# A change to a kernel

A Trainium2 kernel in Tile for eight cores. Each change is traced through the code before it is run; then its result is given, and at the end why.

## The inputs

From the reference program:

~~~python
kernel_name = 'mk_vit_tower_cls_d1_tok_img1024_r4_a092cb'
~~~

The reference program's inputs, by name, type and shape, before any split over the cores:

~~~text
x: bfloat16 [16, 3, 96, 96]
cls_tok: bfloat16 [1, 1, 256]
L0_tok_W: bfloat16 [256, 768]
L0_tok_b: bfloat16 [256]
L0_tok_cls_token: bfloat16 [1, 1, 256]
L0_tok_pos_embed: bfloat16 [1, 37, 256]
L0_attn_w_q: bfloat16 [16, 256, 64]
L0_attn_w_k: bfloat16 [16, 256, 64]
L0_attn_w_v: bfloat16 [16, 256, 64]
L0_attn_w_o: bfloat16 [1024, 256]
L0_ffn_Wr: bfloat16 [256, 8]
L0_ffn_br: bfloat16 [8]
L0_ffn_W1: bfloat16 [8, 256, 1024]
L0_ffn_b1: bfloat16 [8, 1024]
L0_ffn_W2: bfloat16 [8, 1024, 256]
L0_ffn_b2: bfloat16 [8, 256]
~~~

## The kernel

This version passes the check below.

~~~python
import numpy as np
import ml_dtypes
import concourse.bass as bass
from concourse import mybir
from concourse.engine_type import EngineType
from concourse.kernels.custom_comms.operand import DstId, remote_transfer
from concourse.masks import make_identity
from concourse.libnrt import PhysicalAddress, get_dma_mask_from_physical, logical_to_physical_core_id
BF = mybir.dt.bfloat16
F32 = mybir.dt.float32
ALU = mybir.AluOpType
ACTF = mybir.ActivationFunctionType
AX = mybir.AxisListType
NT = 76
PARTS = [slice(0, 38), slice(38, 76)]
GROUPS = [list(range(8))]
def input_shard_spec():
    return {
        "x": (("core_a", "core_b", "hbm"), None, None, None),
        "L0_ffn_W1": (("core_b", "hbm"), None, None),
        "L0_ffn_W2": (("core_b", "hbm"), None, None),
        "L0_ffn_b1": (("core_b", "hbm"), None),
    }
def _tables():
    sel = np.zeros((40, 128), np.float32)
    for b in range(2):
        for t in range(38):
            c = b * 38 + t
            if t == 0:
                sel[39, c] = 1.0
            elif t == 1:
                sel[0, c] = 1.0
                sel[38, c] = 1.0
            else:
                sel[t - 1, c] = 1.0
                sel[37, c] = 1.0
    par = np.zeros((8, 128, 36), np.float32)
    for r in range(8):
        for k in range(4):
            for c in range(8):
                par[r, :, 8 * k + c] = c < (r ^ k)
        par[r, :, 32 + r % 4] = 1
    return sel.astype(ml_dtypes.bfloat16), par.reshape(8 * 128, 36)
def _phys(arm, r):
    return logical_to_physical_core_id(arm.logical - arm.logical % 8 + r, arm.node_id_4)
def _engines(arm, s, d):
    return get_dma_mask_from_physical(_phys(arm, s), _phys(arm, d))
def _send(cc, arm, r, dst, src, sem):
    pa = PhysicalAddress.from_phys(_phys(arm, r))
    cc.remote_dma(dst, src, remote_sem=sem, pid=pa.pnc, routing_id=pa.rid,
                  dma_engine_mask=_engines(arm, arm.logical % 8, r))
def _send_quad(cc, arm, dsts, srcs, sem):
    r = arm.logical % 8
    pas = [PhysicalAddress.from_phys(_phys(arm, r ^ k)) for k in range(1, 4)]
    masks = [_engines(arm, r, r ^ k) for k in range(1, 4)]
    if len(srcs) == 1 and masks[0] == masks[1] == masks[2]:
        cc.remote_dma_fused([remote_transfer(dst_ids=[DstId(rid=pa.rid, pnc=pa.pnc) for pa in pas],
                                             dma_engine_mask=masks[0], remote_sem=sem.sem, src=srcs[0], dsts=dsts)])
    else:
        for k in range(3):
            _send(cc, arm, r ^ (k + 1), dsts[k], srcs[k % len(srcs)], sem)
    return sum(bin(_engines(arm, r ^ k, r)).count("1") for k in range(1, 4))
def kernel(tc, ins, outs):
    nc = tc.nc
    pid = nc.gpsimd.partition_id()
    sel_np, par_np = _tables()
    sel_d = nc.inline_tensor(sel_np, name="sel_tab")
    par_d = nc.inline_tensor(par_np, name="par_tab")
    x, W = ins["x"], ins["L0_tok_W"]
    W1, W2 = ins["L0_ffn_W1"], ins["L0_ffn_W2"]
    V_, S_, G_, T_ = nc.vector, nc.scalar, nc.gpsimd, nc.tensor
    POOL = [mybir.EngineType.Pool]
    with tc.sbuf_pool(name="sb", bufs=1) as P, tc.psum_pool(name="pb", bufs=8) as PB, tc.manual_schedule():
        def bank(shape, dt=F32, name="bk"):
            return PB.tile(shape, dt, name=name, tag="b")
        wpad = P.tile([128, 512], BF, name="wpad")
        V_.memset(wpad[:], 0.0)
        X = P.tile([36, 16, 6, 16], BF, name="X")
        nc.sync.dma_start(out=X[:].rearrange("q p j w -> q (p j w)"),
                          in_=x[:, :, :, :].rearrange("b c (i p) w -> (b c i) (p w)", p=16))
        WT = P.tile([128, 6, 256], BF, name="WT")
        S_.preload_act_table_set("abs_reciprocal_sqrt_and_small")
        S_.dma_start_transpose(out=WT[:], in_=W[:, :])
        ptab = P.tile([40, 256], BF, name="ptab")
        ident = P.tile([128, 128], BF, name="ident")
        G_.dma_start(out=ptab[38:39], in_=ins["L0_tok_cls_token"][0])
        G_.dma_start(out=ptab[39:40], in_=ins["cls_tok"][0])
        G_.dma_start(out=ptab[37:38], in_=ins["L0_tok_b"][:].unsqueeze(0))
        make_identity(nc, ident[:])
        par = P.tile([128, 36], F32, name="par")
        G_.dma_start(out=par[:], in_=par_d[bass.ds(pid * 128, 128), :])
        sel0 = P.tile([40, 128], BF, name="sel0")
        nc.sync.dma_start(out=ptab[0:37], in_=ins["L0_tok_pos_embed"][0])
        nc.sync.dma_start(out=sel0[:], in_=sel_d[:, :])
        wqs, wks = [P.tile([128, 8, 4, 64], BF, name=f"w{nm}s") for nm in "qk"]
        for t, nm in ((wqs, "q"), (wks, "k")):
            src = ins["L0_attn_w_" + nm].rearrange("(x i) (p j) k -> x p i (j k)", x=2, j=4)
            for xx in range(2):
                nc.sync.dma_start(out=t[xx * 64:xx * 64 + 64].rearrange("p i j k -> p i (j k)"), in_=src[xx])
        wv = P.tile([128, 8, 4, 64], BF, name="wv")
        src = ins["L0_attn_w_v"].rearrange("(i x) (p j) k -> x p i (j k)", x=2, j=4)
        for xx in range(2):
            nc.sync.dma_start(out=wv[xx * 64:xx * 64 + 64].rearrange("p i j k -> p i (j k)"), in_=src[xx])
        Wr = P.tile([128, 2, 8], BF, name="Wr")
        nc.sync.dma_start(out=Wr[:], in_=ins["L0_ffn_Wr"].rearrange("(j p) e -> p j e", j=2))
        b1r = P.tile([16, 128], BF, name="b1r")
        nc.sync.dma_start(out=b1r[:], in_=ins["L0_ffn_b1"].rearrange("e (h p) -> (e h) p", p=128))
        br = P.tile([128, 8], BF, name="br")
        V_.memset(br[:], 0.0)
        nc.sync.dma_start(out=br[0:1], in_=ins["L0_ffn_br"][:].unsqueeze(0))
        wo = P.tile([128, 8, 256], BF, name="wo")
        nc.sync.dma_start(out=wo[:], in_=ins["L0_attn_w_o"].rearrange("(i p) d -> p i d", p=128))
        w1s, w2s = [], []
        for e in range(2):
            w1 = P.tile([128, 2, 1024], BF, name=f"w1_{e}")
            nc.sync.dma_start(out=w1[:], in_=W1[e].rearrange("(j p) h -> p j h", j=2))
            w1s.append(w1)
        for e in range(2):
            w2 = P.tile([128, 8, 256], BF, name=f"w2_{e}")
            nc.sync.dma_start(out=w2[:], in_=W2[e].rearrange("(c p) d -> p c d", p=128))
            w2s.append(w2)
        b2 = P.tile([128, 256], BF, name="b2")
        xT = P.tile([128, 2, 3, 128], BF, name="xT")
        V_.memset(xT[:], 0.0)
        eps = P.tile([128, 1], F32, name="eps")
        V_.memset(eps[:], 1e-5)
        ones = P.tile([128, 128], BF, name="ones")
        V_.memset(ones[:], 1.0)
        yT4 = P.tile([128, 4, 2, 64], BF, name="yT4")
        V_.memset(yT4[:], 0.0)
        QT = [P.tile([128, 4, 2, 64], BF, name=f"QT{ch}") for ch in range(2)]
        pes = [P.tile([128, 4, 2, 64], BF, name=f"pe{ch}") for ch in range(2)]
        yp = P.tile([128, 3, 2, NT], BF, name="yp")
        rall = P.tile([128, 8, 8], F32, name="rall")
        rp = P.tile([128, 3, 16], F32, name="rp")
        sl = P.tile([128, 8], F32, name="sl")
        pin = P.tile([128, 3, 2, NT], BF, name="pin")
        fin = P.tile([NT, 8, 256], BF, name="fin")
        rt = P.tile([128, 16], F32, name="rt")
        G_.memset(rt[:], 0.0)
        for t in pes:
            G_.memset(t[:], 0.0)
        ups = P.tile([128, 128], BF, name="ups")
        mk = P.tile([128, 4], BF, name="mk")
        Go = P.tile([128, 128], BF, name="Go")
        spread = P.tile([16, 4, 32], BF, name="spread")
        def warm(n, cols=512):
            junk = bank([128, 512], name="junk")
            for _ in range(n):
                T_.matmul(junk[:, 0:cols], wpad[:, 0:128], wpad[:, 0:cols], start=True, stop=True)
        warm(5)
        xf = []
        for h in range(2):
            Xp = P.tile([36, 6, 8, 16], BF, name=f"Xp{h}")
            V_.tensor_copy(Xp[:], X[:, 8 * h:8 * h + 8].rearrange("q p j w -> q j p w"))
            xf.append(Xp[:].rearrange("q j p w -> q j (p w)"))
        xps = [bank([128, 6, 36], BF, "xps") for _ in range(2)]
        for h in range(2):
            for j in range(6):
                T_.transpose(xps[h][:, j], xf[h][:, j], ident[:36, :36])
            for b in range(2):
                o = xT[:, h, :, b * 38 + 2:b * 38 + 38].rearrange("p c (i j) -> p c i j", j=6)
                i_ = xps[h][:, :, b * 18:b * 18 + 18].rearrange("p j (c i) -> p c i j", c=3)
                (V_.tensor_copy if h == 0 else S_.copy)(o, i_)
        hps = bank([128, 256], name="hps")
        st1 = P.tile([128, 6], F32, name="st1")
        V_.memset(fin[:], 0.0)
        V_.memset(b2[:], 0.0)
        nc.sync.dma_start(out=b2[0:8], in_=ins["L0_ffn_b2"][:])
        V_.memset(sl[:], 0.0)
        V_.memset(Go[:], 0.0)
        V_.memset(spread[:], 0.0)
        V_.tensor_copy(spread[:, :, 0:4], ident[:16, 0:16].rearrange("p (k q) -> p k q", q=4))
        with nc.allow_low_precision("ones and zeros"):
            V_.tensor_reduce(mk[:], ident[:].rearrange("p (k q) -> p q k", q=32)[:, 0:4], AX.X, ALU.add)
        for t in QT:
            S_.copy(t[:].rearrange("p i b t -> p (i b t)"), wpad[:])
        warm(1, 384)
        warm(1, 512)
        for m in range(6):
            T_.matmul(hps[:], xT[:, m % 2, m // 2], WT[:, m], start=(m == 0), stop=False)
        T_.matmul(hps[:], sel0[:], ptab[:], start=False, stop=True)
        def ln_apply(src, st, dst, nm, mid=lambda: None, view=lambda t: t):
            V_.bn_stats(st[:NT], src)
            ag = P.tile([128, 2], F32, name="ag" + nm)
            V_.bn_aggr(ag[:NT], st[:NT])
            rs = P.tile([128, 1], F32, name="rs" + nm)
            S_.activation(rs[:NT], ag[:NT, 1:2], ACTF.Abs_reciprocal_sqrt, bias=eps[:NT])
            mid()
            V_.tensor_scalar(dst, view(src), ag[:NT, 0:1], rs[:NT], ALU.subtract, ALU.mult)
            return ag, rs
        wq, wk = [[P.tile([128, 8, 64], BF, name=f"w{nm}{j}") for j in range(4)] for nm in "qk"]
        for j in range(3):
            G_.tensor_copy(wq[j][:], wqs[:, :, j])
        ybf = P.tile([128, 4, 64], BF, name="ybf")
        ag1, rs = ln_apply(hps[:NT], st1, ybf[:NT].rearrange("t j p -> t p j"), "1",
                           mid=lambda: V_.tensor_copy(wq[3][:], wqs[:, :, 3]),
                           view=lambda t: t.rearrange("t (p j) -> t p j", j=4))
        S_.preload_act_table_set("exp_and_others")
        warm(13, 256)
        yps = bank([128, 4, NT], BF, "yps")
        for j in range(4):
            for r in (slice(0, 64), slice(64, 128)):
                T_.transpose(yps[r, j], ybf[:NT, j], ident[:NT, :NT])
        warm(2, 256)
        r1 = P.tile([128, 2], F32, name="r1")
        V_.tensor_scalar(r1[:NT, 0:1], rs[:NT], 1.0, None, ALU.add)
        V_.tensor_scalar(r1[:NT, 1:2], ag1[:NT, 0:1], rs[:NT], -1.0, ALU.mult, ALU.mult)
        V_.tensor_copy(yT4[:, :, :, 0:38], yps[:].rearrange("p j (b t) -> p j b t", b=2))
        for j in range(4):
            (V_ if j < 3 else G_).tensor_copy(wk[j][:], wks[:, :, j])
        hy = P.tile([128, 256], F32, name="hy")
        S_.activation(hy[:NT], hps[:NT], ACTF.Identity, scale=r1[:NT, 0:1], bias=r1[:NT, 1:2])
        hyb = P.tile([128, 256], BF, name="hyb")
        G_.tensor_copy(hyb[:NT], hy[:NT])
        hyl = P.tile([128, 256], BF, name="hyl")
        G_.tensor_tensor(hyl[:NT], hy[:NT], hyb[:NT], ALU.subtract)
        G_.memset(ups[:], 1.0)
        G_.affine_select(out=ups[:], in_=ups[:], compare_op=ALU.is_gt, fill=0.0, base=0, pattern=[[1, 128]],
                         channel_multiplier=-1)
        with tc.collective(replica_groups=GROUPS, shared_outs=[yp[:], rall[:], rp[:], pin[:], fin[:]], sems=6) as cc:
            s_y, s_ra, s_rp, s_pin, *s_fin = cc.sems
            KT = [P.tile([128, 4, 2, 38], BF, name=f"KT{ch}") for ch in range(2)]
            HALF = (slice(0, 64), slice(64, 128))
            def qk(w, dst, cps, parts):
                n = 8 // parts
                for h in range(parts):
                    ps = [bank([128, n, 38], name="qk") for _ in range(2)]
                    for i in range(h * n // 2, (h + 1) * n // 2):
                        for j in range(4):
                            for c, r in enumerate(HALF):
                                T_.matmul(ps[c][:, 2 * i - h * n:2 * i - h * n + 2],
                                          w[j][r, 2 * i:2 * i + 2].rearrange("p h k -> p (h k)"),
                                          yT4[r, j, :, 0:38], start=(j == 0), stop=(j == 3))
                    for c in range(2):
                        cps[c](dst[c][:].rearrange("p i b t -> p (i b) t")[:, h * n:(h + 1) * n, 0:38], ps[c][:])
            def scores(dst, ch, stop):
                for ii in range(4):
                    for b in range(2):
                        for r in HALF:
                            T_.matmul(dst[r, ii * 2 + b], QT[ch][r, ii, b], KT[ch][r, ii, b],
                                      start=(ii == 0 and b == 0), stop=(stop and ii == 3 and b == 1))
            nmx = []
            def row_max(ch):
                sps = bank([128, 8, 38], name="sps")
                scores(sps, ch, True)
                mx = P.tile([128, 8], BF, name=f"mx{ch}")
                with nc.allow_low_precision("row maximum as the softmax shift"):
                    V_.tensor_reduce(mx[:], sps[:], AX.X, ALU.max, negate=True)
                nmx.append(mx)
            qk(wq, QT, (S_.copy, V_.tensor_copy), 1)
            qk(wk, KT, (S_.copy, V_.tensor_copy), 2)
            psv = [bank([128, 512], name="psv") for _ in range(2)]
            def vmm(js):
                for j in js:
                    for xx, r in enumerate(HALF):
                        T_.matmul(psv[xx][:], yT4[r, j].rearrange("p b t -> p (b t)"), wv[r, :, j],
                                  start=(j == 0), stop=(j == 3))
            pus = [P.tile([128, 8, 38], BF, name=f"pu{ch}") for ch in range(2)]
            spss = {}
            def scores2(ch):
                spss[ch] = bank([128, 8, 38], name="sps2")
                scores(spss[ch], ch, False)
            def fold(ch):
                T_.matmul(spss[ch][:], ident[:], nmx[ch][:].unsqueeze(2).to_broadcast([128, 8, 38]), start=False, stop=True)
                S_.activation(pus[ch][:], spss[ch][:], ACTF.Exp, scale=0.125)
            Vs = [[P.tile([128, 256], BF, name=f"Vs{ch}{xx}") for xx in range(2)] for ch in range(2)]
            def v_copy(ch, xx):
                S_.copy(Vs[ch][xx][:], psv[xx][:, ch * 256:ch * 256 + 256])
            vmm((0,))
            junk = bank([128, 512], name="junk")
            T_.matmul(junk[0:64, 0:38], wpad[0:64, 0:64], wpad[0:64, 0:38], start=True, stop=True)
            row_max(0)
            row_max(1)
            scores2(0)
            scores2(1)
            fold(0)
            fold(1)
            vmm((1, 2, 3))
            for ch in range(2):
                for xx in range(2):
                    v_copy(ch, xx)
            sm = P.tile([128, 2, 8], F32, name="sm")
            rsm = P.tile([128, 2, 8], F32, name="rsm")
            for ch in range(2):
                V_.tensor_reduce(sm[:, ch], pus[ch][:], AX.X, ALU.add)
            for ch in range(2):
                V_.reciprocal(rsm[:, ch], sm[:, ch])
            for eng, ch, h in ((V_, 0, slice(0, 8)), (G_, 1, slice(4, 8)), (V_, 1, slice(0, 4))):
                eng.tensor_tensor(pes[ch][:].rearrange("p i b t -> p (i b) t")[:, h, 0:38], pus[ch][:, h],
                                  rsm[:, ch, h].unsqueeze(2).to_broadcast([128, h.stop - h.start, 38]), ALU.mult)
            zT = [P.tile([128, 4, 2, 38], BF, name=f"zT{ch}") for ch in range(2)]
            ops = bank([128, 256], name="ops")
            for k, t in enumerate((hyb, hyl)):
                T_.matmul(ops[:NT], ident[:NT, :NT], t[:NT], start=(k == 0), stop=False)
            b1p = bank([128, 128], name="b1p")
            T_.matmul(b1p[:], spread[:].rearrange("p k q -> p (k q)"), b1r[:], start=True, stop=True)
            b1 = P.tile([128, 128], BF, name="b1")
            S_.copy(b1[:], b1p[:])
            b1tp = bank([128, 16], BF, name="b1tp")
            T_.transpose(b1tp[:], b1r[:], ident[:16, :16])
            b1T = P.tile([128, 16], F32, name="b1T")
            S_.copy(b1T[:], b1tp[:])
            warm(3, 256)
            PT = []
            for ch in range(2):
                PT.append(P.tile([128, 4, 128], BF, name=f"PT{ch}"))
                for h in range(2):
                    pps = bank([128, 2, 128], BF, "pps")
                    for ii in range(2):
                        T_.transpose(pps[:, ii], pes[ch][:, 2 * h + ii].rearrange("p b t -> p (b t)"), ident[:])
                    (V_.tensor_copy if h == 0 else S_.copy)(PT[ch][:, 2 * h:2 * h + 2], pps[:])
            junk = bank([128, 512], name="junk")
            T_.matmul(junk[0:64, 0:38], wpad[0:38, 0:64], wpad[0:38, 0:38], start=True, stop=True)
            for ch in range(2):
                zp = [bank([128, 4, 38], name="zps") for _ in range(2)]
                for ii in range(4):
                    for d in range(2):
                        for xx, r in enumerate(HALF):
                            b = xx ^ d
                            T_.matmul(zp[b][r, ii], Vs[ch][xx][b * 64:b * 64 + 38, ii * 64:ii * 64 + 64],
                                      PT[ch][b * 64:b * 64 + 38, ii, xx * 64:xx * 64 + 38], start=True, stop=True)
                for b in range(2):
                    (S_.copy if b == 0 else V_.tensor_copy)(zT[ch][:, :, b], zp[b][:])
            warm(1, 64)
            S_.preload_act_table_set("abs_reciprocal_sqrt_and_small")
            for ch in range(2):
                for ii in range(4):
                    i = ch * 4 + ii
                    T_.matmul(ops[:NT, :256], zT[ch][:, ii].rearrange("p b t -> p (b t)"), wo[:, i],
                              start=False, stop=(i == 7))
            own = [[bank([128, 4, NT], name="w1o") for _ in range(2)] for _ in range(2)]
            rows = [[slice(32 * (2 * e + c), 32 * (2 * e + c) + 4) for c in range(2)] for e in range(2)]
            ly = bank([128, 512], name="ly")
            lps = ly[:, 0:8]
            y2ps = ly[:, 256:256 + NT].bitcast(BF).rearrange("p (j t) -> p j t", j=2)
            for e in range(2):
                for c in range(2):
                    T_.matmul(own[e][c][:], b1[rows[e][c]], mk[rows[e][c]].unsqueeze(2).to_broadcast([4, 4, NT]),
                              start=True, stop=False)
            par_ps = {}
            for c in range(2):
                par_ps[c] = bank([128, 2, 3, NT], name="w1p")
                T_.matmul(par_ps[c][:].rearrange("p q k t -> p q (k t)"), b1[rows[1][c]],
                          mk[rows[1][c], 0:2].unsqueeze(2).to_broadcast([4, 2, 3 * NT]), start=True, stop=False)
            for _ in range(8):
                T_.matmul(ly[:, 0:256], wpad[:, 0:128], wpad[:, 0:256], start=True, stop=True)
            st2 = P.tile([128, 6], F32, name="st2")
            y2b = P.tile([128, 256], BF, name="y2b")
            ln_apply(ops[:NT], st2, y2b[:NT], "2")
            S_.preload_act_table_set("gelu_and_others")
            for j in range(2):
                T_.transpose(y2ps[:, j], y2b[:NT, j * 128:(j + 1) * 128], ident[:NT, :NT])
            y2T = P.tile([128, 2, NT], BF, name="y2T")
            V_.tensor_copy(y2T[:], y2ps[:])
            for arm in tc.SwitchCoreId(POOL):
                n = _send_quad(cc, arm, [yp[:, k].rearrange("p j t -> p (j t)") for k in range(3)],
                               [y2T[:].rearrange("p j t -> p (j t)")], s_y)
                cc.wait_inc(s_y, n, acquire=[yp[:]])
            for j in range(2):
                T_.matmul(lps[:NT], y2T[:, j], Wr[:, j], start=(j == 0), stop=False)
            T_.matmul(lps[:NT], ones[:, :NT], br[:], start=False, stop=True)
            top = P.tile([128, 8], F32, name="top")
            V_.max(top[:NT], lps[:NT])
            V_.tensor_scalar(sl[:NT], lps[:NT], top[:NT, 1:2], None, ALU.is_ge)
            inc = cc.remote_dma_broadcast_einops(rall[:], sl[:], remote_sem=s_ra, repeat="R p f -> S p R f")
            cc.wait_inc(s_ra, inc, acquire=[rall[:]])
            fst = P.tile([128, 8], F32, name="fst")
            V_.tensor_scalar(fst[:NT], lps[:NT], top[:NT, 0:1], None, ALU.is_ge)
            dv = P.tile([128, 1], F32, name="dv")
            V_.tensor_tensor(dv[:NT], top[:NT, 0:1], top[:NT, 1:2], ALU.subtract)
            th = P.tile([128, 1], F32, name="th")
            S_.activation(th[:NT], dv[:NT], ACTF.Tanh, scale=0.5)
            V_.tensor_copy(rt[:NT, 0:8], sl[:NT])
            g2 = P.tile([128, 1], F32, name="g2")
            V_.tensor_scalar(g2[:NT], th[:NT], -0.5, 0.5, ALU.mult, ALU.add)
            gb = P.tile([128, 8], F32, name="gb")
            V_.tensor_scalar(gb[:NT], sl[:NT], g2[:NT], None, ALU.mult)
            V_.scalar_tensor_tensor(rt[:NT, 8:16], fst[:NT], th[:NT], gb[:NT], ALU.mult, ALU.add)
            for arm in tc.SwitchCoreId(POOL):
                n = _send_quad(cc, arm, [rp[:, k] for k in range(3)], [rt[:]], s_rp)
                cc.wait_inc(s_rp, n, acquire=[rp[:]])
            hown = [P.tile([128, 8, NT], BF, name=f"ho{e}") for e in range(2)]
            for e in range(2):
                for c in range(2):
                    for q in range(4):
                        hc = 4 * c + q
                        for j in range(2):
                            T_.matmul(own[e][c][:, q], w1s[e][:, j, hc * 128:(hc + 1) * 128], y2T[:, j],
                                      start=False, stop=(q == 3 and j == 1))
                    if (e, c) != (1, 1):
                        S_.activation(hown[e][:, 4 * c:4 * c + 4], own[e][c][:], ACTF.Gelu)
            hpar = [[P.tile([128, 4, 3, NT], BF, name=f"hp{e}{u}") for u in range(2)] for e in range(2)]
            def w1_bank(u, e, c, mid=lambda: None):
                early = (u, e) == (0, 1)
                ps = par_ps[c] if early else bank([128, 2, 3, NT], name="w1p")
                for q in range(2):
                    hc = 4 * c + 2 * u + q
                    for j in range(2):
                        T_.matmul(ps[:, q], w1s[e][:, j, hc * 128:(hc + 1) * 128], yp[:, :, j],
                                  start=(not early and j == 0), stop=(j == 1 and (not early or q == 1)))
                    if q == 0:
                        mid()
                if early:
                    S_.activation(hpar[e][u][:, 2 * c:2 * c + 2], ps[:], ACTF.Gelu)
                else:
                    for q in range(2):
                        hc = 8 * e + 4 * c + 2 * u + q
                        S_.activation(hpar[e][u][:, 2 * c + q], ps[:, q], ACTF.Gelu, bias=b1T[:, hc:hc + 1])
            S2 = P.tile([128, 4, 8], BF, name="S2")
            G4 = P.tile([128, 4, 4, 2], F32, name="G4")
            mine = par[:NT, 32:36].unsqueeze(1).unsqueeze(3)
            def gates_in(ks, src):
                V_.tensor_tensor(G4[:NT, ks], src[:, :, 8:16].rearrange("p k (j e) -> p k j e", e=2),
                                 mine.to_broadcast([NT, ks.stop - ks.start, 4, 2]), ALU.mult)
            V_.tensor_copy(S2[:NT, 0:1], rt[:NT, 0:8].unsqueeze(1))
            gates_in(slice(0, 1), rt[:NT].unsqueeze(1))
            pre = P.tile([128, 4, 8, 8], F32, name="pre")
            V_.tensor_tensor(pre[:NT], rall[:NT].rearrange("p k e -> p e k").unsqueeze(1).to_broadcast([NT, 4, 8, 8]),
                             par[:NT, 0:32].rearrange("p (a k) -> p a k", k=8).unsqueeze(2).to_broadcast([NT, 4, 8, 8]),
                             ALU.mult)
            bg = P.tile([128, 4, 8], BF, name="bg")
            with nc.allow_low_precision("integers up to 7"):
                V_.tensor_reduce(bg[:NT].rearrange("p a e -> p (a e)"), pre[:NT].rearrange("p a e k -> p (a e) k"),
                                 AX.X, ALU.add)
            V_.tensor_copy(S2[:NT, 1:4], rp[:NT, :, 0:8])
            gates_in(slice(1, 4), rp[:NT])
            h2 = P.tile([128, 256], F32, name="h2")
            V_.tensor_copy(h2[:NT], ops[:NT])
            h2b = P.tile([128, 256], BF, name="h2b")
            G_.tensor_copy(h2b[:NT], h2[:NT])
            h2l = P.tile([128, 256], BF, name="h2l")
            G_.tensor_tensor(h2l[:NT], h2[:NT], h2b[:NT], ALU.subtract)
            w1_bank(0, 0, 0)
            w1_bank(0, 0, 1)
            w1_bank(0, 1, 0)
            w1_bank(0, 1, 1)
            rk = bank([128, 4, 8], name="rk")
            T_.matmul(rk[:NT], ups[:NT, :NT], S2[:NT], start=True, stop=False)
            T_.matmul(rk[:NT], ones[:NT, :NT], bg[:NT], start=False, stop=True)
            G5 = P.tile([128, 4, 4, 2], F32, name="G5")
            V_.scalar_tensor_tensor(G5[:NT].rearrange("p k j e -> p (k j e)"), rk[:NT].rearrange("p k e -> p (k e)"), 152.0,
                                    G4[:NT].rearrange("p k j e -> p (k j e)"), ALU.is_lt, ALU.mult)
            Gs = P.tile([128, 4, 2], BF, name="Gs")
            with nc.allow_low_precision("one nonzero term"):
                V_.tensor_reduce(Gs[:NT], G5[:NT].rearrange("p k j e -> p k e j"), AX.X, ALU.add)
            V_.scalar_tensor_tensor(Go[:NT, 0:8], rk[:NT, 0], 152.0, rt[:NT, 8:16], ALU.is_lt, ALU.mult)
            w1_bank(1, 0, 0)
            gpss = []
            Gb = [P.tile([128, 4, NT], BF, name=f"Gb{e}") for e in range(2)]
            def gates_out():
                for e in range(2):
                    gps = bank([128, 4, NT], name="gps")
                    for k in (1, 2, 3, 0):
                        T_.matmul(gps[:, k], Gs[:NT, k, e:e + 1].to_broadcast([NT, 128]), ident[:NT, :NT],
                                  start=True, stop=True)
                    gpss.append(gps)
            w1_bank(1, 0, 1, gates_out)
            w1_bank(1, 1, 0)
            w1_bank(1, 1, 1)
            S_.activation(hown[1][:, 4:8], own[1][1][:], ACTF.Gelu)
            hgp = [[P.tile([128, 4, 3, NT], BF, name=f"hgp{e}{u}") for u in range(2)] for e in range(2)]
            hgo = [P.tile([128, 8, NT], BF, name=f"hgo{e}") for e in range(2)]
            def scale_par(e, u):
                V_.tensor_tensor(hgp[e][u][:].rearrange("p c k t -> p c (k t)"),
                                 hpar[e][u][:].rearrange("p c k t -> p c (k t)"),
                                 Gb[e][:, 1:4].rearrange("p k t -> p (k t)").unsqueeze(1).to_broadcast([128, 4, 3 * NT]),
                                 ALU.mult)
            def scale_own(e):
                V_.tensor_tensor(hgo[e][:], hown[e][:], Gb[e][:, 0].unsqueeze(1).to_broadcast([128, 8, NT]), ALU.mult)
            V_.tensor_copy(Gb[0][:, 1:4], gpss[0][:, 1:4])
            scale_par(0, 0)
            V_.tensor_copy(Gb[1][:, 1:4], gpss[1][:, 1:4])
            scale_par(1, 0)
            scale_par(0, 1)
            scale_par(1, 1)
            for e in range(2):
                V_.tensor_copy(Gb[e][:, 0], gpss[e][:, 0])
            scale_own(0)
            scale_own(1)
            acc = [bank([128, 2, NT], name="acc") for _ in range(3)]
            pout = [P.tile([128, 2, NT], BF, name=f"pout{k}") for k in range(3)]
            def w2_part(u, e, k):
                for d in range(2):
                    for q in range(4):
                        hc = 4 * (q // 2) + 2 * u + q % 2
                        T_.matmul(acc[k][:, d], w2s[e][:, hc, d * 128:(d + 1) * 128], hgp[e][u][:, q, k],
                                  start=(u == 0 and e == 0 and d == 0 and q == 0),
                                  stop=(u == 1 and e == 1 and d == 1 and q == 3))
            for k in range(3):
                w2_part(0, 0, k)
            gtp = bank([128, NT], BF, "gtp")
            T_.transpose(gtp[:], Go[:NT], ident[:NT, :NT])
            gT = P.tile([128, NT], BF, name="gT")
            V_.tensor_copy(gT[:], gtp[:])
            for k in range(3):
                w2_part(0, 1, k)
            for k in range(3):
                for e in range(2):
                    w2_part(1, e, k)
                S_.copy(pout[k][:], acc[k][:])
            for arm in tc.SwitchCoreId(POOL):
                n = _send_quad(cc, arm, [pin[:, k].rearrange("p j t -> p (j t)") for k in range(3)],
                               [pout[k][:].rearrange("p j t -> p (j t)") for k in range(3)], s_pin)
                cc.wait_inc(s_pin, n, acquire=[pin[:]])
            acc = [bank([128, NT], name="acco") for _ in range(2)]
            pto = [P.tile([128, NT], BF, name=f"pto{d}") for d in range(2)]
            tot = [bank([128, 128], name="tot") for _ in range(2)]
            for d in range(2):
                for e in range(2):
                    for hc in range(8):
                        T_.matmul(acc[d][:], w2s[e][:, hc, d * 128:(d + 1) * 128], hgo[e][:, hc],
                                  start=(e == 0 and hc == 0), stop=(e == 1 and hc == 7))
                (S_.copy if d == 0 else V_.tensor_copy)(pto[d][:], acc[d][:])
            res = P.tile([128, 256], BF, name="res")
            DS = (slice(0, 128), slice(128, 256))
            def tot_add(d, lhsT, rhs, **flags):
                T_.matmul(tot[d][:NT], lhsT, rhs, start=flags.get("start", False), stop=flags.get("stop", False))
            for d in range(2):
                tot_add(d, gT[:], b2[:, DS[d]], start=True)
                if d == 0:
                    tot_add(d, pto[d][:], ident[:])
                else:
                    for t in (h2b, h2l):
                        tot_add(d, ident[:NT, :NT], t[:NT, DS[d]])
                for k in range(2):
                    tot_add(d, pin[:, k, d], ident[:])
            tot_add(1, pto[1][:], ident[:])
            for d in range(2):
                tot_add(d, pin[:, 2, d], ident[:], stop=True)
            V_.tensor_tensor(res[:NT, DS[0]], tot[0][:NT], h2[:NT, DS[0]], ALU.add)
            S_.copy(res[:NT, DS[1]], tot[1][:NT])
            for arm in tc.SwitchCoreId(POOL):
                r = arm.logical % 8
                for sl_, sem in zip(PARTS, s_fin):
                    _send(cc, arm, 0, fin[sl_, r], res[sl_], sem)
                if r == 0:
                    n = sum(bin(_engines(arm, k, 0)).count("1") for k in range(8))
                    for sl_, sem in zip(PARTS, s_fin):
                        cc.wait_inc(sem, n, acquire=[fin[sl_]])
        out = outs[0][:].flatten_outer_dims().rearrange("(r p) f -> p r f", r=8)
        for h, sl_ in enumerate(PARTS):
            (nc.sync if h % 2 == 0 else S_).dma_start(out=out[sl_], in_=fin[sl_])
~~~

## The check

Each version is built for the chip and then run in the instruction-level simulator with its race detector on. The run must end, and the outputs must be finite and agree with the reference within bounds. A version can fail by a data race, a semaphore race, a deadlock, NaN or inf, wrong values, a read of memory that it has not written, or a refusal by the build. The simulator fills memory that was never written with NaN and refuses most reads of bytes that still belong to an earlier tile. Tile gives a tile its slot at its first write; tiles of one tag take their slots in the order in which the code first writes them, while other ready work may be reordered; a deadlock over slots is found when the kernel is built.

## Change 1, to the kernel above

~~~diff
--- before.py
+++ after.py
@@ -163,7 +163,6 @@
                 i_ = xps[h][:, :, b * 18:b * 18 + 18].rearrange("p j (c i) -> p c i j", c=3)
                 (V_.tensor_copy if h == 0 else S_.copy)(o, i_)
         hps = bank([128, 256], name="hps")
-        st1 = P.tile([128, 6], F32, name="st1")
         V_.memset(fin[:], 0.0)
         V_.memset(b2[:], 0.0)
         nc.sync.dma_start(out=b2[0:8], in_=ins["L0_ffn_b2"][:])
@@ -180,28 +179,28 @@
         for m in range(6):
             T_.matmul(hps[:], xT[:, m % 2, m // 2], WT[:, m], start=(m == 0), stop=False)
         T_.matmul(hps[:], sel0[:], ptab[:], start=False, stop=True)
-        def ln_apply(src, st, dst, nm, mid=lambda: None, view=lambda t: t):
+        def ln_center(src, dst, nm, view=lambda t: t):
+            st, ag, rs = [P.tile([128, w], F32, name=t + nm) for t, w in (("st", 6), ("ag", 2), ("rs", 1))]
             V_.bn_stats(st[:NT], src)
-            ag = P.tile([128, 2], F32, name="ag" + nm)
             V_.bn_aggr(ag[:NT], st[:NT])
-            rs = P.tile([128, 1], F32, name="rs" + nm)
             S_.activation(rs[:NT], ag[:NT, 1:2], ACTF.Abs_reciprocal_sqrt, bias=eps[:NT])
-            mid()
-            V_.tensor_scalar(dst, view(src), ag[:NT, 0:1], rs[:NT], ALU.subtract, ALU.mult)
-            return ag, rs
+            V_.tensor_scalar(dst, view(src), ag[:NT, 0:1], None, ALU.subtract)
+            dg = P.tile([128, NT], BF, name="dg" + nm)
+            S_.activation(dg[:NT], ident[:NT, :NT], ACTF.Copy, scale=rs[:NT])
+            return ag, rs, dg
         wq, wk = [[P.tile([128, 8, 64], BF, name=f"w{nm}{j}") for j in range(4)] for nm in "qk"]
         for j in range(3):
             G_.tensor_copy(wq[j][:], wqs[:, :, j])
         ybf = P.tile([128, 4, 64], BF, name="ybf")
-        ag1, rs = ln_apply(hps[:NT], st1, ybf[:NT].rearrange("t j p -> t p j"), "1",
-                           mid=lambda: V_.tensor_copy(wq[3][:], wqs[:, :, 3]),
-                           view=lambda t: t.rearrange("t (p j) -> t p j", j=4))
+        ag1, rs, dg = ln_center(hps[:NT], ybf[:NT].rearrange("t j p -> t p j"), "1",
+                                view=lambda t: t.rearrange("t (p j) -> t p j", j=4))
+        V_.tensor_copy(wq[3][:], wqs[:, :, 3])
         S_.preload_act_table_set("exp_and_others")
         warm(13, 256)
         yps = bank([128, 4, NT], BF, "yps")
         for j in range(4):
             for r in (slice(0, 64), slice(64, 128)):
-                T_.transpose(yps[r, j], ybf[:NT, j], ident[:NT, :NT])
+                T_.matmul(yps[r, j], ybf[:NT, j], dg[:NT], start=True, stop=True)
         warm(2, 256)
         r1 = P.tile([128, 2], F32, name="r1")
         V_.tensor_scalar(r1[:NT, 0:1], rs[:NT], 1.0, None, ALU.add)
@@ -345,12 +344,11 @@
                           mk[rows[1][c], 0:2].unsqueeze(2).to_broadcast([4, 2, 3 * NT]), start=True, stop=False)
             for _ in range(8):
                 T_.matmul(ly[:, 0:256], wpad[:, 0:128], wpad[:, 0:256], start=True, stop=True)
-            st2 = P.tile([128, 6], F32, name="st2")
             y2b = P.tile([128, 256], BF, name="y2b")
-            ln_apply(ops[:NT], st2, y2b[:NT], "2")
+            _, _, dg2 = ln_center(ops[:NT], y2b[:NT], "2")
             S_.preload_act_table_set("gelu_and_others")
             for j in range(2):
-                T_.transpose(y2ps[:, j], y2b[:NT, j * 128:(j + 1) * 128], ident[:NT, :NT])
+                T_.matmul(y2ps[:, j], y2b[:NT, j * 128:(j + 1) * 128], dg2[:NT], start=True, stop=True)
             y2T = P.tile([128, 2, NT], BF, name="y2T")
             V_.tensor_copy(y2T[:], y2ps[:])
             for arm in tc.SwitchCoreId(POOL):
~~~

### Trace

1. The diff, hunk by hunk.
 - Hunk 1 removes the tile `st1`, allocated beside `hps`.
 - Hunk 2 replaces `ln_apply` with `ln_center`. It allocates `st`, `ag`, `rs` itself, subtracts only the mean into `dst`, and builds a bf16 `dg` of [128, 76] as `ident` times `rs`.
 - The same hunk moves the `wq[3]` copy out of the `mid` callback to after the call, and turns the eight `T_.transpose(yps[r, j], ...)` into `T_.matmul(yps[r, j], ybf[:NT, j], dg[:NT], start=True, stop=True)`.
 - Hunk 3 removes `st2`, calls `ln_center` for "2", and turns two transposes into `y2ps[:, j]` into matmuls with `dg2`. No semaphore changes.

2. Names and space. The comprehension gives `st1`, `ag1`, `rs1`, then `st2`, `ag2`, `rs2`, with widths 6, 2, 1. `dg1` and `dg2` are new. No other tile carries those names: `r1`, `rsm`, `rt` and `rp` differ. The old `st1` and `st2` have no reader left outside the function. Growth is 152 bytes twice, before padding, which is small. The call sites unpack three values, and `ag1` and `rs` are still bound for `r1`. Nothing breaks here.

3. Are the bytes of `dg` written before they are read? `S_.activation(dg[:NT], ident[:NT, :NT], ACTF.Copy, scale=rs[:NT])` writes rows 0..75 and all 76 columns. The matmul reads `dg[:NT]`, exactly those. `ident` comes from `make_identity` near the start; `rs[:NT]` is written by the activation just before, on the same engine. The Trainium skill says same-engine order alone does not make a statistic visible as the next instruction's scale, but these are tiles that Tile tracks, so the dependency gets its wait. This closes on the tracking of `rs`.

4. Is the scaling activation legal? It reads SBUF and writes SBUF, with a [76, 1] fp32 scale. The kernel already gives a pointer scale to `ACTF.Identity`. Copy is in every table set, and `S_.preload_act_table_set("exp_and_others")` comes after the call, so `abs_reciprocal_sqrt_and_small` is still the active set. The builder's handling of Copy with a pointer scale is not printed; bias is left at its default. No printed line objects.

5. The subtraction. `V_.tensor_scalar(dst, view(src), ag[:NT, 0:1], None, ALU.subtract)` has one PSUM tensor input and one pointer scalar and writes bf16 to SBUF. The form with `None` as second scalar is already used for `r1` and `sl`. `hps` as `[76, 4, 64]` through `"t (p j) -> t p j"` gives [76, 64, 4], matching `dst` rearranged to `t p j`. Legal.

6. The moved copy. `V_.tensor_copy(wq[3][:], wqs[:, :, 3])` still precedes `qk(wq, ...)`, its first reader. It now runs after the subtraction on the same engine instead of before it. No loss.

7. The arithmetic of the new product. For j = 0, r = 0:64: stationary `ybf[:NT, 0]` is [76, 64], moving `dg[:NT]` is [76, 76], output [64, 76]. Element (p, t) is the sum over s of ybf[s, p]·dg[s, t], which is centred[t, p]·rs[t]. That is the normalised value transposed. For j = 3, r = 64:128 the shapes are the same at the other column half. For `y2ps` with j = 1: [76, 128] by [76, 76] gives [128, 76]. Right in value. The extra bf16 rounding of `rs` is a relative error of at most about 2^-8, common to a token's whole row.

8. Now the destination dtype. `yps = bank([128, 4, NT], BF, "yps")` is bf16 in PSUM. It was legal for a transpose, where the output takes the input's dtype. Does a plain matmul get the same allowance? The Trainium skill's PSUM page answers no: TensorE writes fp32 on trn2, except transposes, which write the input dtype uncast; bf16 output from an ordinary matmul does not belong to this chip. The instruction is now `T_.matmul`, and no argument of it marks a transpose; its moving operand is `dg`, not an identity. So the first of the eight, `yps[0:64, 0]`, asks for a bf16 accumulator write.

9. Does some line convert the view to fp32? `bank` passes `dt` straight to `PB.tile`, and the hunk leaves the `yps` line as context. For the second place, `y2ps = ly[:, 256:256 + NT].bitcast(BF)` is 76 fp32 columns viewed as 152 bf16 elements, and that line is also untouched. Both destinations stay bf16, so both places break the same rule. Is there a precedent in the passing kernel? Its other bf16 banks (`xps`, `b1tp`, `pps`, `gtp`) are all written by `T_.transpose`; every `T_.matmul` there writes a `bank` of default F32, or `ly` in F32. None lends support.

10. Bits and bank sharing, were the write accepted. Each of the eight `yps` matmuls has `start=True` and is complete in itself, so clearing the bank's bits loses no open sum. In `ly`, the eight filler matmuls end before, and `lps` opens its own group with `start=(j == 0)` after `y2T` has been read. No open group is cleared.

11. How the broken rule shows. It is a static property of the operand: PSUM output dtype on a matmul instruction. Nothing depends on schedule or data, so a builder check on the operand is the natural place for it to surface. The printed lines do not show the check itself. If no check exists, the numbers would be plausible, since step 7 finds the values right apart from rounding, and the version could then pass.

12. Weighing. No race, deadlock, unwritten read or semaphore change was found; tile order and slots are unchanged. The one fault, certain on every schedule, is the bf16 PSUM destination of the ordinary matmuls into `yps`, repeated at `y2ps`. The forecast is that the build refuses the kernel at the first of these matmuls. The remaining doubt is whether the builder enforces the output dtype.

Verdict before the run: the build refuses it (chance of passing: 17 in 100).

### Result

The version was refused by the build.

~~~text
AssertionError: matmul output must be fp32 out.dtype=bfloat16
~~~

## Trying a fix

Steps 8 and 9 hold. The message's `out.dtype=bfloat16` is the dtype of `yps`, first of the two plain-matmul destinations; `y2ps` repeats the slip. A repair must make both fp32 in PSUM and leave the rounding to bf16 to the existing copies into `yT4` and `y2T`.

~~~diff
--- before.py
+++ after.py
@@ -198,5 +198,5 @@
         S_.preload_act_table_set("exp_and_others")
         warm(13, 256)
-        yps = bank([128, 4, NT], BF, "yps")
+        yps = bank([128, 4, NT], name="yps")
         for j in range(4):
             for r in (slice(0, 64), slice(64, 128)):
@@ -333,5 +333,5 @@
             ly = bank([128, 512], name="ly")
             lps = ly[:, 0:8]
-            y2ps = ly[:, 256:256 + NT].bitcast(BF).rearrange("p (j t) -> p j t", j=2)
+            y2ps = ly[:, 256:256 + 2 * NT].rearrange("p (j t) -> p j t", j=2)
             for e in range(2):
                 for c in range(2):
~~~

Both outputs become fp32. `yps` takes 4 * 76 * 4 = 1216 bytes of a 2048-byte bank; `y2ps` ends at column 408 of 512, clear of `lps`. Each product is complete in itself, as those into `gps` are. The diagonal activations precede the refused matmul, so the first one was accepted by the builder. The remaining risk is numerical: rounding the centred values and `rs` separately adds noise that could flip a close routing choice or exceed the bounds. Chance of passing: 77 in 100.

The patched version passed the check.

The run confirms that both destinations pass once fp32, and that the added rounding stays within the check's bounds; no run tested either edit alone, and the patched version was not run on a chip. The patch cures the fault for the check and gives up nothing of the change, but `y2ps` takes more PSUM columns. The forecast's "The diagonal activations precede the refused matmul" is false for `dg2`: its activation follows the `yps` matmuls.

## Why change 1 failed

On trn2 an ordinary matmul writes fp32 to PSUM; a transpose writes its input dtype uncast. The Trainium skill's PSUM page gives this rule, and the builder asserts the matmul's half. Before the change, `T_.transpose` with bf16 input was the sole writer of both bf16 destinations, which kept them legal.

On a chip. The build refuses this version, so no program exists and nothing reaches a chip.

The trace in hindsight. The forecast was right. Step 8 decided it, and step 9 found the same fault at `y2ps`.

Step 5 is false in "`hps` as `[76, 4, 64]`": the source is `hps[:NT]`, [76, 256], and its view is [76, 64, 4]; [76, 4, 64] is the shape of `ybf[:NT]`.

Step 10 is false in "after `y2T` has been read": the `lps` matmul is itself a reader of `y2T`; what precedes it is the copy out of `y2ps`.

Step 11 left open whether the builder checks the dtype; the message settles that it does. Step 4's doubt over Copy with a pointer scale is settled for the build and simulator by the patched version, as is the effect of step 7's added rounding on the check.

To carry over. When a PE transpose is replaced by an ordinary matmul, check the dtype of its PSUM destination, bitcast views included: on trn2 a transpose may write bf16, a matmul writes fp32, so a destination that was bf16 needs twice the bytes and must still fit in its bank beside its neighbours.
